# Folding the per-token score-shift sum to half the partitions, with the work split across the scalar and GpSimd engines

A Trainium2 kernel in raw Bass, reviewed for correctness before it was run.

## The reference

~~~python
import numpy as np
import jax
import jax.numpy as jnp
def _softmax(x, axis=-1):
    return jax.nn.softmax(x, axis=axis)
def _gelu(x):
    return jax.nn.gelu(x, approximate=True)
def _silu(x):
    return jax.nn.silu(x)
def _sigmoid(x):
    return jax.nn.sigmoid(x)
def _layernorm(x, axis=-1, eps=1e-05):
    m = jnp.mean(x, axis=axis, keepdims=True)
    v = jnp.var(x, axis=axis, keepdims=True)
    return (x - m) / jnp.sqrt(v + eps)
def _scatter_add(tgt, idx, src, axis=0):
    return tgt.at[idx].add(src)
def _segment_sum(src, seg, n):
    return jax.ops.segment_sum(src, seg, n)
kernel_name = 'mk_xattn_seq_d1_seqx_r2_7e8176'
def setup_inputs(seed: int=0):
    np.random.seed(seed)
    _w = jnp.asarray
    def _rec_inputs():
        import jax
        import jax.numpy as jnp
        _rk = jax.random.key(seed)
        x = -0.000125 + 0.9999 * jax.random.normal(jax.random.fold_in(_rk, 1), (16, 100, 512), jnp.float32)
        _lenS = 100 - jax.random.randint(jax.random.fold_in(_rk, 7), (16,), 0, max(1, 100 // 4) + 1, jnp.int32)
        _lenS2 = 722 - jax.random.randint(jax.random.fold_in(_rk, 8), (16,), 0, max(1, 722 // 4) + 1, jnp.int32)
        _ctx_512P = jax.random.normal(jax.random.fold_in(_rk, 11), (16, 16, 256), jnp.float32)
        _ctx_512c = jax.random.dirichlet(jax.random.fold_in(_rk, 511), 0.3 * jnp.ones((16,), jnp.float32), (16, 722))
        _ctx_512t = jnp.einsum('bsk,bkd->bsd', _ctx_512c, _ctx_512P)
        _ctx_512t = _ctx_512t * jax.lax.rsqrt(jnp.mean(jnp.square(_ctx_512t)) + 1e-12) * 0.953939
        ctx_512 = 0.000227908 + 0.99994 * (_ctx_512t + 0.3 * jax.random.normal(jax.random.fold_in(_rk, 611), (16, 722, 256), jnp.float32))
        return (x, ctx_512)
    x, ctx_512 = _rec_inputs()
    def _L0_xattn_setup():
        import jax, jax.numpy as jnp
        import numpy as np
        B, T, E = (8, 2048, 512)
        M, L = (128, 256)
        EPS = 1e-06
        key = jax.random.key(seed)
        ks = jax.random.split(key, 5)
        return {'emb': jax.random.normal(ks[0], (B, T, E), dtype=jnp.float32), 'latent': jax.random.normal(ks[1], (B, M, L), dtype=jnp.float32), 'Wq': jax.random.normal(ks[2], (E, E), dtype=jnp.float32) * (1.0 / np.sqrt(E)), 'bq': jnp.zeros((E,), dtype=jnp.float32), 'Wk': jax.random.normal(ks[3], (L, E), dtype=jnp.float32) * (1.0 / np.sqrt(L)), 'bk': jnp.zeros((E,), dtype=jnp.float32), 'Wv': jax.random.normal(ks[4], (L, E), dtype=jnp.float32) * (1.0 / np.sqrt(L)), 'bv': jnp.zeros((E,), dtype=jnp.float32), 'gamma': jnp.ones((E,), dtype=jnp.float32), 'beta': jnp.zeros((E,), dtype=jnp.float32)}
    _L0_xattn_all = _L0_xattn_setup()
    _L0_xattn_in = {k: v for k, v in _L0_xattn_all.items() if k in ('Wq', 'bq', 'Wk', 'bk', 'Wv', 'bv', 'gamma', 'beta')}
    del _L0_xattn_all
    return {'x': x, 'ctx_512': ctx_512, 'L0_xattn_Wq': _L0_xattn_in['Wq'], 'L0_xattn_bq': _L0_xattn_in['bq'], 'L0_xattn_Wk': _L0_xattn_in['Wk'], 'L0_xattn_bk': _L0_xattn_in['bk'], 'L0_xattn_Wv': _L0_xattn_in['Wv'], 'L0_xattn_bv': _L0_xattn_in['bv'], 'L0_xattn_gamma': _L0_xattn_in['gamma'], 'L0_xattn_beta': _L0_xattn_in['beta']}
def reference(x, ctx_512, L0_xattn_Wq, L0_xattn_bq, L0_xattn_Wk, L0_xattn_bk, L0_xattn_Wv, L0_xattn_bv, L0_xattn_gamma, L0_xattn_beta):
    import jax
    import jax.numpy as jnp
    def _L0_xattn_ref(emb, latent, Wq, bq, Wk, bk, Wv, bv, gamma, beta):
        import jax, jax.numpy as jnp
        import numpy as np
        B, T, E = (8, 2048, 512)
        M, L = (128, 256)
        EPS = 1e-06
        q = jnp.einsum('bte,ef->btf', emb, Wq) + bq
        k = jnp.einsum('bml,le->bme', latent, Wk) + bk
        v = jnp.einsum('bml,le->bme', latent, Wv) + bv
        scale = 1.0 / jnp.sqrt(jnp.asarray(E, dtype=q.dtype))
        w = jnp.einsum('bte,bme->btm', q, k) * scale
        w = jax.nn.softmax(w, axis=1)
        pred = jnp.einsum('btm,bme->bte', w, v)
        x = pred + emb
        mu = jnp.mean(x, axis=-1, keepdims=True)
        var = jnp.var(x, axis=-1, keepdims=True)
        return (x - mu) * jax.lax.rsqrt(var + EPS) * gamma + beta
    x = _L0_xattn_ref(x, ctx_512, L0_xattn_Wq, L0_xattn_bq, L0_xattn_Wk, L0_xattn_bk, L0_xattn_Wv, L0_xattn_bv, L0_xattn_gamma, L0_xattn_beta)
    return x
_drawn_inputs = setup_inputs
def setup_inputs(seed=0):
    import zlib
    import numpy as np
    out = dict(_drawn_inputs(seed))
    spreads = {'L0_xattn_bq': (0.0, 0.1),
     'L0_xattn_bk': (0.0, 0.1),
     'L0_xattn_bv': (0.0, 0.1),
     'L0_xattn_gamma': (1.0, 0.2),
     'L0_xattn_beta': (0.0, 0.1)}
    factors = {}
    for name, (base, spread) in spreads.items():
        noise = np.random.default_rng([zlib.crc32(name.encode()), seed]).standard_normal(out[name].shape)
        drawn = base * np.exp(spread * noise) if base else spread * noise
        out[name] = jnp.asarray(drawn.astype(out[name].dtype))
    for name, factor in factors.items():
        out[name] = (out[name] * factor).astype(out[name].dtype)
    return out
~~~

## The kernel before

This version passed the check below.

Parts that the change does not touch are left out, as marked.

~~~python
from contextlib import ExitStack
import concourse.bass as bass
from concourse import mybir
ALU = mybir.AluOpType
ACT = mybir.ActivationFunctionType
AX = mybir.AxisListType
F32 = mybir.dt.float32
F32R = mybir.dt.float32r
P = 128
EPS = 1e-6
CTX_ROWS = 722
MC_CHUNKS = 6
def xattn(nc, xT, x, ctxT, ctx, Wqk, Wv, bv, gamma, beta, out):
    B, T, E = x.shape
    L = Wv.shape[0]
    EC, LC = E // P, L // P
    M = CTX_ROWS
    MC = MC_CHUNKS
    MP = -(-M // MC)
    KT = ctxT.shape[2]
    ML = M - (MC - 1) * MP
    HALF = MC // 2
    GB = 4
    NG = B // GB
    GT = GB * T
    NT = -(-B * T // P)
    HEAD = B * T - (NT - 1) * P
    EH = EC // 2
    SCALE = float(E) ** -0.5
    assert HALF * T <= 512 and GT <= 512 and NG % 2 == 0 and B % 2 == 0
    with ExitStack() as stack:
        def sb(name, shape, dt=F32):
            return stack.enter_context(nc.sbuf_tensor(name, shape, dt))
        def ps(name, shape):
            return stack.enter_context(nc.psum_tensor(name, shape, F32))
        def sem(name):
            return stack.enter_context(nc.semaphore(name))
        WARM = 7
# ... lines 39 to 47 left out
        bb_col = sb("bb_col", [P, 1])
        wv_in = sb("wv_in", [P, LC, E])
        Wv_hi = sb("Wv_hi", [P, LC, E], F32R)
        Wv_lo = sb("Wv_lo", [P, LC, E], F32R)
        bv_rows = sb("bv_rows", [P, E])
        gamma_rows = sb("gamma_rows", [P, E])
        beta_rows = sb("beta_rows", [P, E])
        ones = sb("ones", [P, P])
        ones_r = sb("ones_r", [P, P], F32R)
        mask = sb("mask", [P, MC])
        neg_half = sb("neg_half", [P, 1])
        xT_in = sb("xT_in", [P, NG, EC, GT])
        xT_hi = sb("xT_hi", [P, 2, EC, GT], F32R)
        xT_lo = sb("xT_lo", [P, 2, EC, GT], F32R)
        xu = sb("xu", [P, 2, GT])
        xu_hi = sb("xu_hi", [P, 2, GT], F32R)
        xu_lo = sb("xu_lo", [P, 2, GT], F32R)
        G = sb("G", [P, LC, B * T])
        c_rows = sb("c_rows", [P, B * T])
        ctxT_in = sb("ctxT_in", [P, 2, KT])
        ctx_in = sb("ctx_in", [P, 2, MC, L])
        x_in = sb("x_in", [P, 2, E])
        scores = sb("scores", [P, 2, MC * T])
        negmax = sb("negmax", [P, 2, MC])
        expo = sb("expo", [P, 2, MC * T])
        expsum = sb("expsum", [P, 2, MC])
        rall = sb("rall", [P, 2, MC])
        rinv = sb("rinv", [P, 2, MC])
        prob = sb("prob", [P, 2, MC * T])
        probsum = sb("probsum", [P, B * T])
        U_lo = sb("U_lo", [P, LC, B * T], F32R)
        wsum = sb("wsum", [P, 2])
# ... lines 80 to 86 left out
        ps_w = ps("ps_w", [P, 512])
        ps_c = ps("ps_c", [P, 512])
        w_in = [sem(f"w_in{c}") for c in range(EC)]
        xT_loaded = [[sem(f"xT_loaded{g}_{h}") for h in range(2)] for g in range(NG)]
# ... lines 91 to 103 left out
        W_summed = sem("W_summed")
        wkq_step = sem("wkq_step")
        gbias_summed = sem("gbias_summed")
        Whi_set = sem("Whi_set")
        Wlo_set = sem("Wlo_set")
        u_set = sem("u_set")
        gbias_set = sem("gbias_set")
        bb_set = sem("bb_set")
        Wvhi_set = sem("Wvhi_set")
        Wvlo_set = sem("Wvlo_set")
        mask_set = sem("mask_set")
        first_xThi_set = sem("first_xThi_set")
        xThi_set = sem("xThi_set")
        xTlo_set = sem("xTlo_set")
        xu_step = sem("xu_step")
        xuhi_set = sem("xuhi_set")
        xulo_set = sem("xulo_set")
        G_summed = sem("G_summed")
        c_summed = sem("c_summed")
        G_set = sem("G_set")
        c_set = sem("c_set")
        S_done = sem("S_done")
        S_read = sem("S_read")
        negmax_set = sem("negmax_set")
        exp_done = sem("exp_done")
        rall_set = sem("rall_set")
        rinv_set = sem("rinv_set")
        prob_set = sem("prob_set")
        probsum_set = sem("probsum_set")
        U_done = sem("U_done")
        Uhi_set = sem("Uhi_set")
# ... lines 135 to 181 left out
        LAST = NT - 1
        EHALF = E // 2
# ... lines 184 to 195 left out
        def first_two(b):
            return b < 2
        def each_turn(turn, first, last=B):
            for b in range(first, last):
                turn(b, b % 2)
        def exists(b):
            return 0 <= b < B
        def wait_upper_x(engine, g, h):
            if g == 0 and h == 1:
                engine.wait_ge(first_xThi_set, 1)
            else:
                engine.wait_ge(xThi_set, 2 * g + h + (1 if g == 0 else 0))
        block = stack.enter_context(nc.Block())
        @block.sync
        def _(sp):
            for c in range(EC):
                sp.dma_start(wqk[:, c, :], Wqk[c]).then_inc(w_in[c], 16)
            def load_group(g):
                for h in range(2):
                    sp.dma_start(xT_in[:, g, h * EH:(h + 1) * EH, :],
                                 xT[g, h].rearrange("p (c t) -> p c t", t=GT)).then_inc(xT_loaded[g][h], 16)
            def load_ctxT(b, q):
                sp.dma_start(ctxT_in[:, q, 0:LC * M], ctxT[b, :, 0:LC * M]).then_inc(ctxT_loaded[q], 16)
# ... lines 219 to 263 left out
        def _(pe):
# ... lines 265 to 272 left out
            for f in range(EC):
# ... lines 274 to 279 left out
                if f < EC - 1:
# ... lines 281 to 285 left out
                    for e in blocks:
                        nc.tensor.matmul(banks[e][:, 0:L + 2], wq_lo[:, f, e * P:(e + 1) * P], wk_hi[:, f, :],
                                         start=False, stop=False)
            pe.wait_ge(wklo_set, EC)
            pe.wait_ge(wqlo_set, EC)
            for e in range(EC):
                nc.tensor.matmul(banks[e][:, 0:L + 2], wq_hi[:, EC - 1, e * P:(e + 1) * P], wk_lo[:, EC - 1, :],
                                 start=False, stop=False)
                nc.tensor.matmul(banks[e][:, 0:L + 2], wq_lo[:, EC - 1, e * P:(e + 1) * P], wk_hi[:, EC - 1, :],
                                 start=False, stop=True).then_inc(W_summed, 1)
            def bias_sums():
                pe.wait_ge(wkq_step, EC)
                for c in range(LC):
                    last = nc.tensor.matmul(ps_w[:, c:c + 1], wkq[:, (EC - 1) % 2, c * P:(c + 1) * P], ones[:, 0:1],
                                            start=True, stop=True)
                last.then_inc(gbias_summed, 1)
            def project(g):
                q = g % 2
                bank = ps_Y if q == 0 else ps_U
                if g == 1:
                    pe.wait_ge(u_set, EC)
# ... lines 307 to 309 left out
                for wpart, xpart in ((W_hi, xT_hi), (W_hi, xT_lo), (W_lo, xT_hi)):
                    for e in range(EC):
                        if xpart is xT_lo and e % EH == 0:
                            pe.wait_ge(xTlo_set, 2 * g + e // EH + 1)
                        if n < EC and e % EH == 0:
                            wait_upper_x(pe, g, e // EH)
                        if g == 0 and xpart is xT_hi:
                            pe.wait_ge(Whi_set if wpart is W_hi else Wlo_set, e + 1)
                        for c in range(LC):
                            last = nc.tensor.matmul(bank[:, c, 0:GT], wpart[:, e, c * P:(c + 1) * P],
                                                    xpart[:, q, e, :], start=(n == 0), stop=(n == 3 * EC - 1))
                        n += 1
                    if g == 1 and n == EC:
                        bias_sums()
                last.then_inc(G_summed, 1)
            def sum_shift(g):
                pe.wait_ge(xuhi_set, g + 1)
                pe.wait_ge(xulo_set, g + 1)
                if g >= 1:
                    pe.wait_ge(c_set, g)
                else:
                    pe.wait_ge(onesr_set, 1)
                nc.tensor.matmul(ps_c[:, 0:GT], ones_r[:, :], xu_hi[:, g % 2, :], start=True, stop=False)
                nc.tensor.matmul(ps_c[:, 0:GT], ones_r[:, :], xu_lo[:, g % 2, :], start=False, stop=True).then_inc(c_summed, 1)
            def scores_of(b, q):
                pe.wait_ge(ctxT_loaded[q], 8 * (b - q) + 16)
                pe.wait_ge(G_set, b // GB + 1)
                if b > 0:
                    pe.wait_ge(S_read, b)
                else:
                    pe.wait_ge(scores_zeroed, 1)
                for c in range(MC):
                    for l in range(LC):
                        last = nc.tensor.matmul(ps_scores(c)[0:rows(c), :],
                                                ctxT_in[:, q, l * M + c * MP:l * M + c * MP + rows(c)],
                                                G[:, l, bass.ds(b * T, T)], start=(l == 0), stop=(l == LC - 1))
                last.then_inc(S_done, 1)
            def weighted_ctx(b, q):
                pe.wait_ge(ctx_loaded[q], 8 * (b - q) + 16)
                pe.wait_ge(prob_set, b + 1)
                if not first_two(b):
                    pe.wait_ge(Ulo_set, b - 1)
                else:
                    pe.wait_ge(G_set, NG)
                for l in range(LC):
                    for c in range(MC):
                        last = nc.tensor.matmul(ps_U[:, q, l * T:(l + 1) * T],
                                                ctx_in[0:rows(c), q, c, l * P:(l + 1) * P],
                                                prob[0:rows(c), q, c * T:(c + 1) * T], start=(c == 0), stop=(c == MC - 1))
                last.then_inc(U_done, 1)
            def weight_sum(j):
                pe.wait_ge(probsum_set, last_batch(j) + 1)
                if j > 0:
                    pe.wait_ge(wsum_set, j)
                nc.tensor.matmul(ps_w[0:tile_rows(j), 0:1], probsum[0:MP, tokens(j)], ones[0:MP, 0:1],
                                 start=True, stop=True).then_inc(wsum_done, 1)
            def values(j):
                q = j % 2
# ... lines 368 to 377 left out
                last.then_inc(Y_done, 1)
            def turn(b, q):
                if exists(b):
                    scores_of(b, q)
# ... lines 382 to 423 left out
            for l in range(LC):
                for upart, vpart in ((U_hi, Wv_hi), (U_hi, Wv_lo), (U_lo, Wv_hi)):
                    if upart is U_lo:
                        pe.wait_ge(late_Ulo_set, l + 1)
                    else:
                        pe.wait_ge(late_Uhi_set, l + 1)
                    last = nc.tensor.matmul(ps_Y[:, 1 - LAST % 2, :], upart[:, l, tokens(LAST - 1)], vpart[:, l, :],
                                            start=(l == 0 and upart is U_hi and vpart is Wv_hi),
                                            stop=(l == LC - 1 and upart is U_lo))
            last.then_inc(Y_done, 1)
            late_U(2)
# ... lines 435 to 437 left out
            def last_values(l, h):
                for upart, vpart in ((U_hi, Wv_hi), (U_hi, Wv_lo), (U_lo, Wv_hi)):
                    if upart is U_lo:
                        pe.wait_ge(late_Ulo_set, l + 3)
                    else:
                        pe.wait_ge(late_Uhi_set, l + 3)
                    done = nc.tensor.matmul(last_Y[h], upart[:, l, tokens(LAST)], vpart[:, l, halves[h]],
                                            start=(l == 0 and upart is U_hi and vpart is Wv_hi),
                                            stop=(l == LC - 1 and upart is U_lo))
                return done
            last_values(0, 0)
# ... lines 449 to 452 left out
        def _(act):
            def upper_half(g):
                q = g % 2
                if g >= 2:
                    act.wait_ge(G_summed, g - 1)
                for h in range(1 if g == 0 else 2):
                    act.wait_ge(xT_loaded[g][h], 16)
                    nc.scalar.activation(xT_hi[:, q, h * EH:(h + 1) * EH, :], xT_in[:, g, h * EH:(h + 1) * EH, :],
                                         ACT.Copy).then_inc(xThi_set, 1)
            def take_group(g):
                bank = ps_Y if g % 2 == 0 else ps_U
                act.wait_ge(G_summed, g + 1)
                for c in range(LC):
                    last = nc.scalar.activation(G[:, c, g * GT:(g + 1) * GT], bank[:, c, 0:GT], ACT.Identity,
                                                bias=g_bias[:, c:c + 1])
                last.then_inc(G_set, 1)
            def upper_shift(g):
                act.wait_ge(xu_step, EC * (g + 1))
                if g >= 2:
                    act.wait_ge(c_summed, g - 1)
                nc.scalar.activation(xu_hi[:, g % 2, :], xu[:, (EC - 1) % 2, :], ACT.Copy).then_inc(xuhi_set, 1)
            def take_shift(g):
                act.wait_ge(c_summed, g + 1)
                nc.scalar.activation(c_rows[:, g * GT:(g + 1) * GT], ps_c[:, 0:GT], ACT.Copy).then_inc(c_set, 1)
            def exponentials(b, q):
                act.wait_ge(negmax_set, b + 1)
                if not first_two(b):
                    act.wait_ge(prob_set, b - 1)
                for c in range(MC):
                    last = nc.scalar.activation(expo[0:MP, q, c * T:(c + 1) * T], scores[0:MP, q, c * T:(c + 1) * T],
                                                ACT.Exp, bias=negmax[0:MP, q, c:c + 1],
                                                accum_out=expsum[0:MP, q, c:c + 1])
                last.then_inc(exp_done, 1)
            def upper_U(b, q):
                act.wait_ge(U_done, b + 1)
                nc.scalar.activation(U_hi[:, :, batch_tokens(b)],
                                     ps_U[:, q, 0:LC * T].rearrange("p (l t) -> p l t", t=T),
                                     ACT.Copy).then_inc(Uhi_set, 1)
            def value_bias(j):
                q, n = j % 2, tile_rows(j)
                act.wait_ge(wsum_done, j + 1)
                nc.scalar.activation(wsum[0:n, q:q + 1], ps_w[0:n, 0:1], ACT.Copy).then_inc(wsum_set, 1)
                act.wait_ge(wsum_set, j + 1)
                if j >= 2:
                    act.wait_ge(resid_set, j - 1)
                nc.scalar.activation(bvw[0:n, q, :], bv_rows[0:n, :], ACT.Copy, scale=wsum[0:n, q:q + 1]).then_inc(bvw_set, 1)
            def scale_rows(j):
                q, n = j % 2, tile_rows(j)
                act.wait_ge(centred_set, j + 1)
                act.wait_ge(rstd_set, j + 1)
                if j >= 2:
                    act.wait_ge(result_set, j - 1)
                nc.scalar.activation(scaled[0:n, q, :], centred[0:n, q, :], ACT.Copy,
                                     scale=rstd[0:n, q:q + 1]).then_inc(scaled_set, 1)
            def store(j):
                act.wait_ge(result_set, j + 1)
                act.dma_start(out_rows[tokens(j), :], result[0:tile_rows(j), j % 2, :]).then_inc(out_stored[j % 2], 16)
            def turn(b, q):
                if exists(b - 3):
                    upper_U(b - 3, 1 - q)
# ... lines 513 to 519 left out
            banks = [ps_S[:, 0, :], ps_S[:, 1, :], ps_U[:, 0, :], ps_U[:, 1, :]]
            act.wait_ge(consts_set, 1)
            nc.scalar.activation(ones_r[:, :], ones[:, :], ACT.Copy).then_inc(onesr_set, 1)
            for f in range(EC):
                act.wait_ge(w_in[f], 16)
                part = split_columns(f)
                nc.scalar.activation(wq_hi[:, f, part], wqT[:, f, part], ACT.Copy).then_inc(wqhi_set, 1)
            upper_half(0)
            for e in range(EC):
                act.wait_ge(W_summed, e + 1)
                nc.scalar.activation(W_hi[:, e, :], banks[e][:, 0:L], ACT.Copy, scale=SCALE).then_inc(Whi_set, 1)
            upper_half(1)
            act.wait_ge(gbias_summed, 1)
            nc.scalar.activation(g_bias[:, :], ps_w[:, 0:LC], ACT.Copy, scale=SCALE).then_inc(gbias_set, 1)
            act.wait_ge(gbias_set, 1)
            take_group(0)
            upper_half(2)
            upper_shift(0)
            take_group(1)
            upper_half(3)
            take_shift(0)
            exponentials(0, 0)
            take_group(2)
            upper_shift(1)
            act.wait_ge(wv_loaded, 16)
            nc.scalar.activation(Wv_hi[:, :, :], wv_in[:, :, :], ACT.Copy).then_inc(Wvhi_set, 1)
            exponentials(1, 1)
            take_group(3)
            act.wait_ge(rows_in, 48)
            upper_shift(2)
            upper_U(0, 0)
            exponentials(2, 0)
            take_shift(1)
            value_bias(0)
            exponentials(3, 1)
            turn(4, 0)
            take_shift(2)
            each_turn(turn, 5, 9)
            upper_shift(3)
            turn(9, 1)
            turn(10, 0)
            take_shift(3)
            each_turn(turn, 11)
            def late_upper(n):
                b, l = late_parts[n]
                act.wait_ge(late_U_done, n + 1)
                nc.scalar.activation(U_hi[:, l, batch_tokens(b)], ps_U[:, l, l * T:(l + 1) * T], ACT.Copy).then_inc(late_Uhi_set, 1)
            upper_U(B - 3, 1)
            value_bias(NT - 3)
            late_upper(0)
            value_bias(NT - 2)
            scale_rows(NT - 4)
            late_upper(1)
            value_bias(NT - 1)
            scale_rows(NT - 3)
            late_upper(2)
            late_upper(3)
            scale_rows(NT - 2)
            act.wait_ge(last_result_set, 1)
            act.dma_start(out_rows[tokens(LAST), halves[0]], scaled[:, LAST % 2, halves[0]]).then_inc(out_stored[LAST % 2], 16)
        @block.vector
        def _(dve):
            nc.vector.memset(ones[:, :], 1.0).then_inc(consts_set, 1)
            nc.vector.memset(neg_half[:, :], -0.5).then_inc(consts_set, 1)
            for c in range(EC):
# ... lines 585 to 588 left out
                nc.vector.tensor_tensor(wk_lo[:, c, :], wkT[:, c, :], wk_hi[:, c, :].bitcast(F32),
                                        ALU.subtract).then_inc(wklo_set, 1)
                dve.wait_ge(wqhi_set, c + 1)
                nc.vector.tensor_tensor(wq_lo[:, c, part], wqT[:, c, part], wq_hi[:, c, part].bitcast(F32),
                                        ALU.subtract).then_inc(wqlo_set, 1)
            def weigh_by_bq():
                for c in range(EC):
                    if c == 0:
                        nc.vector.tensor_scalar(wkq[:, 0, :], wkT[:, 0, :], bq_col[:, 0:1], None, ALU.mult).then_inc(wkq_step, 1)
                    else:
                        dve.wait_ge(wkq_step, c)
                        nc.vector.scalar_tensor_tensor(wkq[:, c % 2, :], wkT[:, c, :], bq_col[:, c:c + 1],
                                                       wkq[:, (c - 1) % 2, :], ALU.mult, ALU.add).then_inc(wkq_step, 1)
            banks = [ps_S[:, 0, :], ps_S[:, 1, :], ps_U[:, 0, :], ps_U[:, 1, :]]
            def lower_half(g, parts=(0, 1)):
                q = g % 2
                if g >= 2:
                    dve.wait_ge(G_summed, g - 1)
                for h in parts:
                    wait_upper_x(dve, g, h)
                    nc.vector.tensor_tensor(xT_lo[:, q, h * EH:(h + 1) * EH, :], xT_in[:, g, h * EH:(h + 1) * EH, :],
                                            xT_hi[:, q, h * EH:(h + 1) * EH, :].bitcast(F32),
                                            ALU.subtract).then_inc(xTlo_set, 1)
            def weigh_by_u(g, terms=tuple(range(EC))):
                if g >= 1 and 0 in terms:
                    dve.wait_ge(xulo_set, g)
                for e in terms:
                    if e == 0:
                        nc.vector.tensor_scalar(xu[:, 0, :], xT_in[:, g, 0, :], u_col[:, 0:1], bb_col[:, 0:1],
                                                ALU.mult, ALU.add).then_inc(xu_step, 1)
                    else:
                        dve.wait_ge(xu_step, EC * g + e)
                        nc.vector.scalar_tensor_tensor(xu[:, e % 2, :], xT_in[:, g, e, :], u_col[:, e:e + 1],
                                                       xu[:, (e - 1) % 2, :], ALU.mult, ALU.add).then_inc(xu_step, 1)
            def lower_shift(g):
                dve.wait_ge(xuhi_set, g + 1)
                if g >= 2:
                    dve.wait_ge(c_summed, g - 1)
                nc.vector.tensor_tensor(xu_lo[:, g % 2, :], xu[:, (EC - 1) % 2, :],
                                        xu_hi[:, g % 2, :].bitcast(F32), ALU.subtract).then_inc(xulo_set, 1)
            def maxima(b, q):
                dve.wait_ge(c_set, b // GB + 1)
                dve.wait_ge(S_done, b + 1)
                if not first_two(b):
                    dve.wait_ge(exp_done, b - 1)
                shift = c_rows[0:MP, bass.ds(b * T, T)].unsqueeze(1).unsqueeze(1).to_broadcast([MP, 2, HALF, T])
                nc.vector.tensor_tensor(split_chunks(scores[0:MP, q, :]),
                                        ps_S[0:MP, :, 0:HALF * T].rearrange("p b (c t) -> p b c t", t=T),
                                        shift, ALU.add).then_inc(S_read, 1)
                dve.wait_ge(S_read, b + 1)
                nc.vector.tensor_reduce(negmax[0:MP, q, :], scores[0:MP, q, :].rearrange("p (c t) -> p c t", t=T),
                                        AX.X, ALU.max, negate=True).then_inc(negmax_set, 1)
            def normaliser(b, q):
                dve.wait_ge(exp_done, b + 1)
                nc.vector.reciprocal(rall[0:MP, q, :], expsum[0:MP, q, :]).then_inc(rall_set, 1)
                dve.wait_ge(rall_set, b + 1)
                nc.vector.tensor_tensor(rinv[0:MP, q, :], rall[0:MP, q, :], mask[0:MP, :], ALU.mult).then_inc(rinv_set, 1)
            def chunk_sum(b, q):
                dve.wait_ge(prob_set, b + 1)
                nc.vector.tensor_reduce(probsum[0:MP, batch_tokens(b)], prob[0:MP, q, :].rearrange("p (c t) -> p t c", t=T),
                                        AX.X, ALU.add).then_inc(probsum_set, 1)
            def lower_U(b, q):
                dve.wait_ge(Uhi_set, b + 1)
                nc.vector.tensor_tensor(U_lo[:, :, batch_tokens(b)],
                                        ps_U[:, q, 0:LC * T].rearrange("p (l t) -> p l t", t=T),
                                        U_hi[:, :, batch_tokens(b)].bitcast(F32), ALU.subtract).then_inc(Ulo_set, 1)
            def add_residual(j):
                q, n = j % 2, tile_rows(j)
                dve.wait_ge(Y_done, j + 1)
                dve.wait_ge(resid_set, j + 1)
                nc.vector.tensor_tensor(ps_Y[0:n, q, :], ps_Y[0:n, q, :], resid[0:n, q, :], ALU.add).then_inc(y_set, 1)
            def row_stats(j):
                q, n = j % 2, tile_rows(j)
# ... lines 662 to 664 left out
            def aggregate(j):
# ... lines 666 to 668 left out
                if j >= 2:
                    dve.wait_ge(scaled_set, j - 1)
                nc.vector.tensor_scalar(vareps[0:n, q:q + 1], meanvar[0:n, q, 1:2], EPS, None, ALU.add).then_inc(vareps_set, 1)
            def centred_rows(j):
                q, n = j % 2, tile_rows(j)
                nc.vector.scalar_tensor_tensor(centred[0:n, q, :], ps_Y[0:n, q, :], meanvar[0:n, q, 0:1], gamma_rows[0:n, :],
                                               ALU.subtract, ALU.mult).then_inc(centred_set, 1)
            def centre(j):
                aggregate(j)
                centred_rows(j)
            def turn(b, q):
                j = tile_of(b - 3)
                if exists(b - 3):
# ... lines 682 to 693 left out
            for e in range(EC):
                dve.wait_ge(Whi_set, e + 1)
                nc.vector.scalar_tensor_tensor(W_lo[:, e, :], banks[e][:, 0:L], SCALE, W_hi[:, e, :].bitcast(F32),
                                               ALU.mult, ALU.subtract).then_inc(Wlo_set, 1)
            for e in range(EC):
                nc.vector.tensor_scalar(u_col[:, e:e + 1], banks[e][:, L:L + 1], SCALE, None, ALU.mult).then_inc(u_set, 1)
            weigh_by_bq()
            lower_half(1)
            dve.wait_ge(wkq_step, EC)
            nc.vector.tensor_scalar(bb_col[:, :], wkq[:, (EC - 1) % 2, L:L + 1], SCALE, None, ALU.mult).then_inc(bb_set, 1)
            dve.wait_ge(bb_set, 1)
            dve.wait_ge(u_set, EC)
            nc.vector.memset(ps_scores(MC - 1), 0.0).then_inc(scores_zeroed, 1)
            weigh_by_u(0)
            lower_half(2, (0,))
            lower_shift(0)
            lower_half(2, (1,))
            dve.wait_ge(mask_set, 2)
            dve.wait_ge(scores_zeroed, 1)
            maxima(0, 0)
            lower_half(3)
            weigh_by_u(1)
            normaliser(0, 0)
            maxima(1, 1)
            chunk_sum(0, 0)
            normaliser(1, 1)
            lower_shift(1)
            weigh_by_u(2)
            maxima(2, 0)
            lower_U(0, 0)
            lower_shift(2)
            chunk_sum(1, 1)
            maxima(3, 1)
            normaliser(2, 0)
            dve.wait_ge(rows_in, 48)
            add_residual(0)
            row_stats(0)
            centre(0)
            lower_U(1, 1)
            normaliser(3, 1)
            maxima(4, 0)
            chunk_sum(2, 0)
            add_residual(1)
            row_stats(1)
            chunk_sum(3, 1)
            centre(1)
            lower_U(2, 0)
            normaliser(4, 0)
            maxima(5, 1)
            weigh_by_u(3, (0, 1))
            chunk_sum(4, 0)
            turn(6, 0)
            weigh_by_u(3, (2,))
            turn(7, 1)
            weigh_by_u(3, (3,))
            turn(8, 0)
            turn(9, 1)
            lower_shift(3)
            each_turn(turn, 10, B - 1)
            lower_U(B - 4, 0)
            normaliser(B - 2, 0)
            maxima(B - 1, 1)
            add_residual(NT - 4)
            row_stats(NT - 4)
            chunk_sum(B - 2, 0)
            aggregate(NT - 4)
            lower_U(B - 3, 1)
            normaliser(B - 1, 1)
            centred_rows(NT - 4)
            def late_lower(n):
                b, l = late_parts[n]
                dve.wait_ge(late_Uhi_set, n + 1)
                nc.vector.tensor_tensor(U_lo[:, l, batch_tokens(b)], ps_U[:, l, l * T:(l + 1) * T],
                                        U_hi[:, l, batch_tokens(b)].bitcast(F32), ALU.subtract).then_inc(late_Ulo_set, 1)
            def centred_half(j, h, done):
                q = j % 2
                nc.vector.scalar_tensor_tensor(centred[:, q, halves[h]], ps_Y[:, q, halves[h]], meanvar[:, q, 0:1],
                                               gamma_rows[:, halves[h]], ALU.subtract, ALU.mult).then_inc(done, 1)
            def scale_and_shift(j, h, done):
                q = j % 2
                nc.vector.scalar_tensor_tensor(scaled[:, q, halves[h]], centred[:, q, halves[h]], rstd[:, q:q + 1],
                                               beta_rows[:, halves[h]], ALU.mult, ALU.add).then_inc(done, 1)
            late_lower(0)
            chunk_sum(B - 1, 1)
# ... lines 778 to 791 left out
            for h in range(2):
                dve.wait_ge(last_Y_done, h + 1)
                nc.vector.tensor_tensor(last_y[h], last_Y[h], resid[:, q, halves[h]], ALU.add).then_inc(last_y_set, 1)
            dve.wait_ge(last_y_set, 2)
            nc.vector.bn_stats(stats[:, q, :], ps_Y[:, q, :]).then_inc(stats_set, 1)
# ... lines 797 to 799 left out
            dve.wait_ge(scaled_set, NT - 2)
            nc.vector.tensor_scalar(vareps[:, q:q + 1], meanvar[:, q, 1:2], EPS, None, ALU.add).then_inc(vareps_set, 1)
            nc.vector.scalar_tensor_tensor(centred[:, q, :], ps_Y[:, q, :], meanvar[:, q, 0:1], gamma_rows[:, :],
                                           ALU.subtract, ALU.mult).then_inc(centred_set, 1)
            dve.wait_ge(centred_set, NT)
            dve.wait_ge(rstd_set, NT)
            dve.wait_ge(result_set, NT - 2)
            for h in range(2):
                scale_and_shift(LAST, h, last_result_set)
        @block.gpsimd
        def _(pool):
            nc.gpsimd.memset(mask[:, :], 1.0).then_inc(mask_set, 1)
            pool.wait_ge(mask_set, 1)
            nc.gpsimd.affine_select(out=mask[:, MC - 1:MC], in_=mask[:, MC - 1:MC], compare_op=ALU.is_ge, fill=0.0,
                                    base=ML - 1, pattern=[[0, 1]], channel_multiplier=-1).then_inc(mask_set, 1)
            def probabilities(b, q):
                pool.wait_ge(rinv_set, b + 1)
                if not first_two(b):
                    pool.wait_ge(U_done, b - 1)
                    pool.wait_ge(probsum_set, b - 1)
                nc.gpsimd.tensor_tensor(prob[0:MP, q, :].rearrange("p (c t) -> p c t", t=T),
                                        expo[0:MP, q, :].rearrange("p (c t) -> p c t", t=T),
                                        rinv[0:MP, q, :].unsqueeze(2).to_broadcast([MP, MC, T]),
                                        ALU.mult).then_inc(prob_set, 1)
            def residual(j):
                q, n = j % 2, tile_rows(j)
                pool.wait_ge(x_loaded[q], 16 * (j // 2) + 16)
                pool.wait_ge(bvw_set, j + 1)
                if j >= 2:
                    pool.wait_ge(y_set, j - 1)
                nc.gpsimd.tensor_tensor(resid[0:n, q, :], x_in[0:n, q, :], bvw[0:n, q, :], ALU.add).then_inc(resid_set, 1)
            def inverse_deviation(j):
                q, n = j % 2, tile_rows(j)
                pool.wait_ge(vareps_set, j + 1)
                nc.gpsimd.tensor_tensor(rstd[0:n, q:q + 1], vareps[0:n, q:q + 1], neg_half[0:n, :], ALU.pow).then_inc(rstd_set, 1)
            def finish(j):
                q, n = j % 2, tile_rows(j)
                pool.wait_ge(scaled_set, j + 1)
                if j >= 2:
                    pool.wait_ge(out_stored[q], 16 * (j // 2))
                nc.gpsimd.tensor_tensor(result[0:n, q, :], scaled[0:n, q, :], beta_rows[0:n, :], ALU.add).then_inc(result_set, 1)
            def turn(b, q):
                if tile_of(b - 4) is not None:
                    inverse_deviation(tile_of(b - 4))
                if tile_of(b - 3) is not None:
                    residual(tile_of(b - 3))
                if tile_of(b - 4) is not None:
                    finish(tile_of(b - 4))
                if exists(b - 1):
                    probabilities(b - 1, 1 - q)
            pool.wait_ge(mask_set, 2)
            pool.wait_ge(consts_set, 2)
            turn(1, 1)
            pool.wait_ge(Wvhi_set, 1)
            nc.gpsimd.tensor_tensor(Wv_lo[:, :, :], wv_in[:, :, :], Wv_hi[:, :, :].bitcast(F32),
                                    ALU.subtract).then_inc(Wvlo_set, 1)
            pool.wait_ge(rows_in, 48)
            each_turn(turn, 2)
            inverse_deviation(NT - 4)
            probabilities(B - 1, 1)
            residual(NT - 3)
            residual(NT - 2)
            finish(NT - 4)
            inverse_deviation(NT - 3)
            residual(NT - 1)
            inverse_deviation(NT - 2)
            finish(NT - 3)
            finish(NT - 2)
            inverse_deviation(NT - 1)
def kernel(x, ctx_512, L0_xattn_Wq, L0_xattn_bq, L0_xattn_Wk, L0_xattn_bk, L0_xattn_Wv, L0_xattn_bv,
           L0_xattn_gamma, L0_xattn_beta):
    import numpy as np
    import concourse.bacc as bacc
# ... lines 873 to 875 left out
    B, T, E = x.shape
    _, M, L = ctx.shape
    assert M == CTX_ROWS
    groups, EC = 4, E // P
    MP = -(-M // MC_CHUNKS)
    GT = B // groups * T
    xT = x.reshape(groups, GT, 2, EC // 2, P).transpose(0, 2, 4, 3, 1).reshape(groups, 2, P, EC // 2 * GT)
    pitch = -(-(L // P) * M // 64) * 64
    ctxT = np.zeros((B, P, pitch), ctx.dtype)
# ... lines 885 to 907 left out
    args = [nc.dram_tensor(n, a.shape, F32, kind="ExternalInput").ap() for n, a in arrays.items()]
    out = nc.dram_tensor("out", x.shape, F32, kind="ExternalOutput").ap()
# ... lines 910 to 912 left out
~~~

## The change

The per-token shift `c_rows` is a sum of `xu` over 128 partitions, made by a ones-matmul over a high part and a low part. For groups 1 to 3 the change adds the upper 64 partitions onto the lower 64 first. It then stores the high part in partitions 0–63 and the low part in partitions 64–127 of one tile, `xu_parts`, so one matmul replaces two. The subtraction moves from the vector engine to GpSimd, the scalar engine lifts and rounds, and group 0 keeps its short two-matmul path.

~~~diff
--- before.py
+++ after.py
@@ -59,10 +59,13 @@
         xT_in = sb("xT_in", [P, NG, EC, GT])
         xT_hi = sb("xT_hi", [P, 2, EC, GT], F32R)
         xT_lo = sb("xT_lo", [P, 2, EC, GT], F32R)
         xu = sb("xu", [P, 2, GT])
-        xu_hi = sb("xu_hi", [P, 2, GT], F32R)
-        xu_lo = sb("xu_lo", [P, 2, GT], F32R)
+        xu_hi = sb("xu_hi", [P, GT], F32R)
+        xu_lo = sb("xu_lo", [P, GT], F32R)
+        xu_fold = sb("xu_fold", [P // 2, GT])
+        xu_upper = sb("xu_upper", [P // 2, GT])
+        xu_parts = sb("xu_parts", [P, 2, GT], F32R)
         G = sb("G", [P, LC, B * T])
         c_rows = sb("c_rows", [P, B * T])
         ctxT_in = sb("ctxT_in", [P, 2, KT])
         ctx_in = sb("ctx_in", [P, 2, MC, L])
@@ -115,8 +118,11 @@
         first_xThi_set = sem("first_xThi_set")
         xThi_set = sem("xThi_set")
         xTlo_set = sem("xTlo_set")
         xu_step = sem("xu_step")
+        xu_lifted = sem("xu_lifted")
+        xu_folded = sem("xu_folded")
+        parts_lo_set = sem("parts_lo_set")
         xuhi_set = sem("xuhi_set")
         xulo_set = sem("xulo_set")
         G_summed = sem("G_summed")
         c_summed = sem("c_summed")
@@ -323,15 +329,17 @@
                         bias_sums()
                 last.then_inc(G_summed, 1)
             def sum_shift(g):
                 pe.wait_ge(xuhi_set, g + 1)
-                pe.wait_ge(xulo_set, g + 1)
                 if g >= 1:
+                    pe.wait_ge(parts_lo_set, g)
                     pe.wait_ge(c_set, g)
+                    nc.tensor.matmul(ps_c[:, 0:GT], ones_r[:, :], xu_parts[:, g % 2, :], start=True, stop=True).then_inc(c_summed, 1)
                 else:
+                    pe.wait_ge(xulo_set, 1)
                     pe.wait_ge(onesr_set, 1)
-                nc.tensor.matmul(ps_c[:, 0:GT], ones_r[:, :], xu_hi[:, g % 2, :], start=True, stop=False)
-                nc.tensor.matmul(ps_c[:, 0:GT], ones_r[:, :], xu_lo[:, g % 2, :], start=False, stop=True).then_inc(c_summed, 1)
+                    nc.tensor.matmul(ps_c[:, 0:GT], ones_r[:, :], xu_hi[:, :], start=True, stop=False)
+                    nc.tensor.matmul(ps_c[:, 0:GT], ones_r[:, :], xu_lo[:, :], start=False, stop=True).then_inc(c_summed, 1)
             def scores_of(b, q):
                 pe.wait_ge(ctxT_loaded[q], 8 * (b - q) + 16)
                 pe.wait_ge(G_set, b // GB + 1)
                 if b > 0:
@@ -466,12 +474,20 @@
                     last = nc.scalar.activation(G[:, c, g * GT:(g + 1) * GT], bank[:, c, 0:GT], ACT.Identity,
                                                 bias=g_bias[:, c:c + 1])
                 last.then_inc(G_set, 1)
             def upper_shift(g):
-                act.wait_ge(xu_step, EC * (g + 1))
-                if g >= 2:
-                    act.wait_ge(c_summed, g - 1)
-                nc.scalar.activation(xu_hi[:, g % 2, :], xu[:, (EC - 1) % 2, :], ACT.Copy).then_inc(xuhi_set, 1)
+                if g == 0:
+                    act.wait_ge(xu_step, EC)
+                    nc.scalar.activation(xu_hi[:, :], xu[:, (EC - 1) % 2, :], ACT.Copy).then_inc(xuhi_set, 1)
+                else:
+                    act.wait_ge(xu_step, EC * (g + 1))
+                    if g >= 2:
+                        act.wait_ge(xu_folded, g - 1)
+                    nc.scalar.activation(xu_upper[:, :], xu[P // 2:P, (EC - 1) % 2, :], ACT.Copy).then_inc(xu_lifted, 1)
+                    act.wait_ge(xu_folded, g)
+                    if g >= 3:
+                        act.wait_ge(c_summed, g - 1)
+                    nc.scalar.activation(xu_parts[0:P // 2, g % 2, :], xu_fold[:, :], ACT.Copy).then_inc(xuhi_set, 1)
             def take_shift(g):
                 act.wait_ge(c_summed, g + 1)
                 nc.scalar.activation(c_rows[:, g * GT:(g + 1) * GT], ps_c[:, 0:GT], ACT.Copy).then_inc(c_set, 1)
             def exponentials(b, q):
@@ -545,19 +561,18 @@
             nc.scalar.activation(Wv_hi[:, :, :], wv_in[:, :, :], ACT.Copy).then_inc(Wvhi_set, 1)
             exponentials(1, 1)
             take_group(3)
             act.wait_ge(rows_in, 48)
-            upper_shift(2)
             upper_U(0, 0)
             exponentials(2, 0)
             take_shift(1)
+            upper_shift(2)
             value_bias(0)
             exponentials(3, 1)
             turn(4, 0)
             take_shift(2)
-            each_turn(turn, 5, 9)
+            each_turn(turn, 5, 10)
             upper_shift(3)
-            turn(9, 1)
             turn(10, 0)
             take_shift(3)
             each_turn(turn, 11)
             def late_upper(n):
@@ -609,24 +624,24 @@
                     nc.vector.tensor_tensor(xT_lo[:, q, h * EH:(h + 1) * EH, :], xT_in[:, g, h * EH:(h + 1) * EH, :],
                                             xT_hi[:, q, h * EH:(h + 1) * EH, :].bitcast(F32),
                                             ALU.subtract).then_inc(xTlo_set, 1)
             def weigh_by_u(g, terms=tuple(range(EC))):
-                if g >= 1 and 0 in terms:
-                    dve.wait_ge(xulo_set, g)
+                if g == 1 and 0 in terms:
+                    dve.wait_ge(xulo_set, 1)
+                if g >= 2 and 0 in terms:
+                    dve.wait_ge(xu_folded, g - 1)
                 for e in terms:
                     if e == 0:
                         nc.vector.tensor_scalar(xu[:, 0, :], xT_in[:, g, 0, :], u_col[:, 0:1], bb_col[:, 0:1],
                                                 ALU.mult, ALU.add).then_inc(xu_step, 1)
                     else:
                         dve.wait_ge(xu_step, EC * g + e)
                         nc.vector.scalar_tensor_tensor(xu[:, e % 2, :], xT_in[:, g, e, :], u_col[:, e:e + 1],
                                                        xu[:, (e - 1) % 2, :], ALU.mult, ALU.add).then_inc(xu_step, 1)
-            def lower_shift(g):
-                dve.wait_ge(xuhi_set, g + 1)
-                if g >= 2:
-                    dve.wait_ge(c_summed, g - 1)
-                nc.vector.tensor_tensor(xu_lo[:, g % 2, :], xu[:, (EC - 1) % 2, :],
-                                        xu_hi[:, g % 2, :].bitcast(F32), ALU.subtract).then_inc(xulo_set, 1)
+            def lower_shift():
+                dve.wait_ge(xuhi_set, 1)
+                nc.vector.tensor_tensor(xu_lo[:, :], xu[:, (EC - 1) % 2, :], xu_hi[:, :].bitcast(F32),
+                                        ALU.subtract).then_inc(xulo_set, 1)
             def maxima(b, q):
                 dve.wait_ge(c_set, b // GB + 1)
                 dve.wait_ge(S_done, b + 1)
                 if not first_two(b):
@@ -705,9 +720,9 @@
             dve.wait_ge(u_set, EC)
             nc.vector.memset(ps_scores(MC - 1), 0.0).then_inc(scores_zeroed, 1)
             weigh_by_u(0)
             lower_half(2, (0,))
-            lower_shift(0)
+            lower_shift()
             lower_half(2, (1,))
             dve.wait_ge(mask_set, 2)
             dve.wait_ge(scores_zeroed, 1)
             maxima(0, 0)
@@ -716,13 +731,11 @@
             normaliser(0, 0)
             maxima(1, 1)
             chunk_sum(0, 0)
             normaliser(1, 1)
-            lower_shift(1)
             weigh_by_u(2)
             maxima(2, 0)
             lower_U(0, 0)
-            lower_shift(2)
             chunk_sum(1, 1)
             maxima(3, 1)
             normaliser(2, 0)
             dve.wait_ge(rows_in, 48)
@@ -747,9 +760,8 @@
             turn(7, 1)
             weigh_by_u(3, (3,))
             turn(8, 0)
             turn(9, 1)
-            lower_shift(3)
             each_turn(turn, 10, B - 1)
             lower_U(B - 4, 0)
             normaliser(B - 2, 0)
             maxima(B - 1, 1)
@@ -846,16 +858,36 @@
                 if tile_of(b - 4) is not None:
                     finish(tile_of(b - 4))
                 if exists(b - 1):
                     probabilities(b - 1, 1 - q)
+            def fold_shift(g):
+                pool.wait_ge(xu_step, EC * (g + 1))
+                if g >= 2:
+                    pool.wait_ge(parts_lo_set, g - 1)
+                pool.wait_ge(xu_lifted, g)
+                nc.gpsimd.tensor_tensor(xu_fold[:, :], xu[0:P // 2, (EC - 1) % 2, :], xu_upper[:, :], ALU.add).then_inc(xu_folded, 1)
+                pool.wait_ge(xu_folded, g)
+            def lower_parts(g):
+                pool.wait_ge(xuhi_set, g + 1)
+                nc.gpsimd.tensor_tensor(xu_parts[P // 2:P, g % 2, :], xu_fold[:, :],
+                                        xu_parts[0:P // 2, g % 2, :].bitcast(F32), ALU.subtract).then_inc(parts_lo_set, 1)
             pool.wait_ge(mask_set, 2)
             pool.wait_ge(consts_set, 2)
+            fold_shift(1)
             turn(1, 1)
+            lower_parts(1)
             pool.wait_ge(Wvhi_set, 1)
             nc.gpsimd.tensor_tensor(Wv_lo[:, :, :], wv_in[:, :, :], Wv_hi[:, :, :].bitcast(F32),
                                     ALU.subtract).then_inc(Wvlo_set, 1)
             pool.wait_ge(rows_in, 48)
-            each_turn(turn, 2)
+            turn(2, 0)
+            fold_shift(2)
+            lower_parts(2)
+            each_turn(turn, 3, 9)
+            fold_shift(3)
+            turn(9, 1)
+            lower_parts(3)
+            each_turn(turn, 10)
             inverse_deviation(NT - 4)
             probabilities(B - 1, 1)
             residual(NT - 3)
             residual(NT - 2)
~~~

## The check

The check is the build for the chip, then a run in the instruction-level simulator with its race detector on. The run must end, and the outputs must be finite and agree with the reference within bounds. The ways it can end:

A. it passes
B. a data race: two accesses to the same memory (SBUF, PSUM or DRAM) that nothing orders, a PSUM bank conflict among them
C. a semaphore race: a wait that different increments can meet, or an increment or clear that is not ordered with a wait and can change what the wait sees
D. deadlock or hang: instructions wait on each other for ever, whether the build finds the cycle, the simulator stops, or the run times out
E. NaN or inf turns up in an output or on the way
F. wrong values: finite, but they differ from the reference by more than the check allows
G. a read of memory that was never written or still holds another tile's data, or an access out of bounds
H. the build refuses the kernel: no space, an operand or instruction that the hardware rules do not allow, or a check of the builder such as low-precision accumulation
I. the chip stops the program with an error

## The review, before the run

Real sizes: B=16, T=100, EC=4, GT=400, NG=4, NT=13, HEAD=64.

**Buffers, found safe**
- `xu`: `weigh_by_u(g)` for g≥2 waits `xu_folded` ≥ g-1. That fold waited for `xu_step` 4g and `xu_lifted` g-1, so the DVE chain, the ACT lift and the Pool read are all finished. Group 1 still waits `xulo_set` 1.
- `xu_upper`: ACT rewrites it after `xu_folded` ≥ g-1.
- `xu_fold`: Pool rewrites it after `parts_lo_set` ≥ g-1, and `lower_parts(g-1)` had waited `xuhi_set` g, which covers the ACT read. Pool's own read-after-write has `pool.wait_ge(xu_folded, g)`, the wait the Trainium skill's GPSIMD page asks for between cores.
- `xu_parts`: the slots are 1, 0, 1. Only g=3 reuses one, and `act.wait_ge(c_summed, 2)` covers `sum_shift(1)`. Pool's write of the upper half inherits this through `xuhi_set` 4.
- `ps_c`: `c_set` ≥ g is unchanged.
- Counts: `xuhi_set` reaches 4; `xu_lifted`, `xu_folded` and `parts_lo_set` reach 3. Each has one incrementing engine.

**Shapes and numerics**
- Slices start at partition 0 or 64 with 64 rows, and each two-input operation has both inputs at partition 0.
- Pool already writes F32R for `Wv_lo`.
- The fold adds one fp32 rounding, and the hi+lo total over 128 rows is the same sum.
- SBUF grows by 3200 bytes per partition. The hidden allocations leave some doubt about space.

**Order across engines, groups 1 and 2**
- Group 1: Pool `fold_shift(1)` needs `xu_step` 8 (DVE, after `maxima(0,0)` and `lower_half(3)`) and the lift (ACT, after `take_group(2)`). Neither needs Pool's later work.
- Group 2: Pool waits after `turn(2,0)` for a lift that follows `exponentials(2,0)` and `take_shift(1)`. These need `prob_set` 1 and `parts_lo_set` 1, both already given. `residual(0)` needs `value_bias(0)`, which follows on ACT. No cycle.

**Group 3: least trust**
- Pool runs `each_turn(turn, 3, 9)`, `fold_shift(3)`, `turn(9, 1)`. The fold holds all of Pool's turn 9 behind `pool.wait_ge(xu_lifted, g)` with g=3.
- ACT now runs `each_turn(turn, 5, 10)` and only then `upper_shift(3)`. The third lift therefore comes after all of ACT's turn 9. Before the change it stood ahead of turn 9.
- So nothing in ACT's turn 9 may need Pool's turn 9.
- `exponentials(9)` needs `prob_set` 8, which Pool's turn 8 gives. `upper_U(6)` needs `prob_set` 7, also given.
- Tile 4 ends at token 64+4·128-1 = 575, in batch 5, so `tile_of(5)` is 4. Pool's turn 9 starts with `inverse_deviation(tile_of(b - 4))`, which is tile 4 and gives `rstd_set` 5.
- `scale_rows(4)` on ACT waits `act.wait_ge(rstd_set, j + 1)`, also 5. The body of ACT's `turn` is partly hidden.
- Pool's `finish(tile_of(b - 4))` waits for that scale ahead of `probabilities(b-1)`, and `exponentials(b+1)` needs those probabilities. So `scale_rows(tile_of(b-4))` sits either in ACT's turn b or at the front of turn b+1. The matching offset, turn b, is the natural pairing.
- In that case the cycle is closed. ACT turn 9 waits for `rstd_set` 5, Pool has it behind `fold_shift(3)`, and Pool waits for `xu_lifted` 3 behind ACT turn 9.
- If the scaling lags one turn, ACT's turn 9 scales tile 3, whose `rstd` comes from Pool's turn 8, and the order holds. Under that layout the old place of `upper_shift(3)` would itself have hung, which would explain the move. This is the main case for a pass.

The hidden PE order does not add a cycle. In the old code `prob_set` 3 already sat behind `residual(0)`, `value_bias(0)` and `take_shift(1)`, so `weighted_ctx(2)` must follow `sum_shift(1)`.

Chances: A 29%, B 4%, C 1%, D 56%, E 1%, F 2%, G 1%, H 5%, I 1%.

Forecast: D

## The result

The version failed with a data race.

~~~text
RaceCondition: Serialization hazard (Pool instruction with Q7 core 4 writing SBUF partitions 64-79 then Pool instruction with Q7 core 0 writing SBUF partitions 64-79): the earlier instruction is Pool instruction #9 and engine Pool is only synchronized with Pool instructions through #8 when the current instruction issues; two Q7 cores both reading, or both writing, the same 16 SBUF partitions at the same time can corrupt data and hang the Pool engine (seen on trn2 hardware). Make the Pool engine wait for the earlier instruction's completion before it issues the current one.
Earlier instruction:
I-1904 :  PL TensorTensor wait:S[rinv_set]>=1 out=[dt.float32@prob_set:[[1200, 121], [1, 600]]] in=[dt.float32@expo_set:[[1200, 121], [1, 600]], dt.float32@rinv_set:[[12, 121], [1, 6], [0, 100]]] op=AluOpType.mult  update:S[prob_set]++1
Current instruction:
I-1906 :  PL TensorTensor wait:S[xuhi_set]>=2 out=[dt.float32r@xu_parts_set+51600:[[800, 64], [1, 400]]] in=[dt.float32@xu_fold_set:[[400, 64], [1, 400]], dt.float32@xu_parts_set+400:[[800, 64], [1, 400]]] op=AluOpType.subtract  update:S[parts_lo_set]++1
~~~

## The repair

A later version passed the same check. Against the failing version:

~~~diff
--- before.py
+++ after.py
@@ -402,20 +402,21 @@
             project(3)
             turn(2, 0)
             sum_shift(1)
             pe.wait_ge(Wvhi_set, 1)
             pe.wait_ge(Wvlo_set, 1)
             turn(3, 1)
             turn(4, 0)
             sum_shift(2)
             each_turn(turn, 5, 11)
+            turn(11, 1)
             sum_shift(3)
-            each_turn(turn, 11)
+            each_turn(turn, 12)
             def late_U(n):
                 b, l = late_parts[n]
                 pe.wait_ge(ctx_loaded[b % 2], 8 * (b - b % 2) + 16)
                 pe.wait_ge(prob_set, b + 1)
                 if n < 2:
                     pe.wait_ge(Ulo_set, B - 3 + l)
                 else:
                     pe.wait_ge(late_Ulo_set, n - 1)
                 for c in range(MC):
@@ -468,27 +469,28 @@
                     nc.scalar.activation(xT_hi[:, q, h * EH:(h + 1) * EH, :], xT_in[:, g, h * EH:(h + 1) * EH, :],
                                          ACT.Copy).then_inc(xThi_set, 1)
             def take_group(g):
                 bank = ps_Y if g % 2 == 0 else ps_U
                 act.wait_ge(G_summed, g + 1)
                 for c in range(LC):
                     last = nc.scalar.activation(G[:, c, g * GT:(g + 1) * GT], bank[:, c, 0:GT], ACT.Identity,
                                                 bias=g_bias[:, c:c + 1])
                 last.then_inc(G_set, 1)
+            def lift(g):
+                act.wait_ge(xu_step, EC * (g + 1))
+                if g >= 2:
+                    act.wait_ge(xu_folded, g - 1)
+                nc.scalar.activation(xu_upper[:, :], xu[P // 2:P, (EC - 1) % 2, :], ACT.Copy).then_inc(xu_lifted, 1)
             def upper_shift(g):
                 if g == 0:
                     act.wait_ge(xu_step, EC)
                     nc.scalar.activation(xu_hi[:, :], xu[:, (EC - 1) % 2, :], ACT.Copy).then_inc(xuhi_set, 1)
                 else:
-                    act.wait_ge(xu_step, EC * (g + 1))
-                    if g >= 2:
-                        act.wait_ge(xu_folded, g - 1)
-                    nc.scalar.activation(xu_upper[:, :], xu[P // 2:P, (EC - 1) % 2, :], ACT.Copy).then_inc(xu_lifted, 1)
                     act.wait_ge(xu_folded, g)
                     if g >= 3:
                         act.wait_ge(c_summed, g - 1)
                     nc.scalar.activation(xu_parts[0:P // 2, g % 2, :], xu_fold[:, :], ACT.Copy).then_inc(xuhi_set, 1)
             def take_shift(g):
                 act.wait_ge(c_summed, g + 1)
                 nc.scalar.activation(c_rows[:, g * GT:(g + 1) * GT], ps_c[:, 0:GT], ACT.Copy).then_inc(c_set, 1)
             def exponentials(b, q):
                 act.wait_ge(negmax_set, b + 1)
@@ -550,37 +552,42 @@
             act.wait_ge(gbias_set, 1)
             take_group(0)
             upper_half(2)
             upper_shift(0)
             take_group(1)
             upper_half(3)
             take_shift(0)
             exponentials(0, 0)
             take_group(2)
-            upper_shift(1)
+            lift(1)
             act.wait_ge(wv_loaded, 16)
             nc.scalar.activation(Wv_hi[:, :, :], wv_in[:, :, :], ACT.Copy).then_inc(Wvhi_set, 1)
+            upper_shift(1)
             exponentials(1, 1)
             take_group(3)
             act.wait_ge(rows_in, 48)
+            lift(2)
             upper_U(0, 0)
             exponentials(2, 0)
             take_shift(1)
             upper_shift(2)
             value_bias(0)
             exponentials(3, 1)
             turn(4, 0)
             take_shift(2)
-            each_turn(turn, 5, 10)
+            each_turn(turn, 5, 9)
+            lift(3)
+            turn(9, 1)
             upper_shift(3)
             turn(10, 0)
+            turn(11, 1)
             take_shift(3)
-            each_turn(turn, 11)
+            each_turn(turn, 12)
             def late_upper(n):
                 b, l = late_parts[n]
                 act.wait_ge(late_U_done, n + 1)
                 nc.scalar.activation(U_hi[:, l, batch_tokens(b)], ps_U[:, l, l * T:(l + 1) * T], ACT.Copy).then_inc(late_Uhi_set, 1)
             upper_U(B - 3, 1)
             value_bias(NT - 3)
             late_upper(0)
             value_bias(NT - 2)
             scale_rows(NT - 4)
@@ -860,39 +867,42 @@
                 if exists(b - 1):
                     probabilities(b - 1, 1 - q)
             def fold_shift(g):
                 pool.wait_ge(xu_step, EC * (g + 1))
                 if g >= 2:
                     pool.wait_ge(parts_lo_set, g - 1)
                 pool.wait_ge(xu_lifted, g)
                 nc.gpsimd.tensor_tensor(xu_fold[:, :], xu[0:P // 2, (EC - 1) % 2, :], xu_upper[:, :], ALU.add).then_inc(xu_folded, 1)
                 pool.wait_ge(xu_folded, g)
-            def lower_parts(g):
+            def lower_parts(g, probs):
+                pool.wait_ge(prob_set, probs)
                 pool.wait_ge(xuhi_set, g + 1)
                 nc.gpsimd.tensor_tensor(xu_parts[P // 2:P, g % 2, :], xu_fold[:, :],
                                         xu_parts[0:P // 2, g % 2, :].bitcast(F32), ALU.subtract).then_inc(parts_lo_set, 1)
+                pool.wait_ge(parts_lo_set, g)
             pool.wait_ge(mask_set, 2)
             pool.wait_ge(consts_set, 2)
             fold_shift(1)
             turn(1, 1)
-            lower_parts(1)
+            lower_parts(1, 1)
             pool.wait_ge(Wvhi_set, 1)
             nc.gpsimd.tensor_tensor(Wv_lo[:, :, :], wv_in[:, :, :], Wv_hi[:, :, :].bitcast(F32),
                                     ALU.subtract).then_inc(Wvlo_set, 1)
             pool.wait_ge(rows_in, 48)
             turn(2, 0)
             fold_shift(2)
-            lower_parts(2)
+            lower_parts(2, 2)
             each_turn(turn, 3, 9)
             fold_shift(3)
             turn(9, 1)
-            lower_parts(3)
-            each_turn(turn, 10)
+            turn(10, 0)
+            lower_parts(3, 10)
+            each_turn(turn, 11)
             inverse_deviation(NT - 4)
             probabilities(B - 1, 1)
             residual(NT - 3)
             residual(NT - 2)
             finish(NT - 4)
             inverse_deviation(NT - 3)
             residual(NT - 1)
             inverse_deviation(NT - 2)
             finish(NT - 3)
~~~

## Which parts matter

Each of these was run through the same check:

- only the part of the repair at lines 411 to 412 (from `sum_shift(3)`) of the failing version: failed with a data race, as before
- only the part of the repair at lines 477 to 485 (from `def upper_shift(g):`) of the failing version: deadlocked ("DeadlockException: Deadlock detected! / simulate(): machine quiescent with 26 timeline(s) still parked — deadlock: /   core 0 I-1098: parked on SemWait { wait: SyncWait { sync_type: semaphore, id: 145, ant_name: Some("xu_folded"), wait_mode: sem_ge_imm, wait_value: Some(1), wait_reg: None }, receive_overhead_ns: 8 }")
- the repair without its part at lines 411 to 412 (from `sum_shift(3)`) of the failing version: passed the check
- the repair without its part at lines 559 to 565 (from `upper_shift(1)`) of the failing version: deadlocked ("DeadlockException: Deadlock detected! / simulate(): machine quiescent with 26 timeline(s) still parked — deadlock: /   core 0 I-1098: parked on SemWait { wait: SyncWait { sync_type: semaphore, id: 145, ant_name: Some("xu_folded"), wait_mode: sem_ge_imm, wait_value: Some(1), wait_reg: None }, receive_overhead_ns: 8 }")

## Why

**The fault.** `lower_parts` is a GpSimd instruction whose output sits 64 partitions above its inputs. It writes `xu_parts[P // 2:P, g % 2, :]` from `xu_fold[:, :]` and `xu_parts[0:P // 2, g % 2, :]`. The tool's message assigns its output partitions 64-79 to Q7 core 0. For an ordinary instruction starting at partition 0, those partitions are written by core 4.

The first call comes straight after `turn(1, 1)`, whose last act is `probabilities(0, 0)`. That writes `prob[0:MP, ...]` with MP = ceil(722/6) = 121, so its core 4 writes partitions 64-79.

The two printed instructions can be identified:
- I-1904 waits `rinv_set` >= 1 and writes `prob` at offset 0 over 121 partitions. That is `probabilities(0, 0)`.
- I-1906 waits `xuhi_set` >= 2 and writes `xu_parts` at offset 51600 = 64·800 + 400, which is partition 64, slot 1. That is `lower_parts(1)`.

Between them Pool has no wait on `prob_set`. The only wait is `pool.wait_ge(xuhi_set, g + 1)`. ACT raises it in `upper_shift(1)` after `xu_folded` reaches 1, and the fold stands before `probabilities(0, 0)` in Pool's order. So core 0 may finish its share of the product and begin writing partitions 64-79 of `xu_parts` while core 4 is still writing partitions 64-79 of `prob`. The tensors and bytes differ. The hazard is two cores writing the same 16 partitions at once.

**What removes it.** The new first line of `lower_parts`, `pool.wait_ge(prob_set, probs)`, holds Pool until the preceding probabilities are complete. The values fit: `probabilities(b)` brings `prob_set` to b+1, and the latest call is b = 0, 1 and 9, giving 1, 2 and 10. `probabilities` is the last instruction of Pool's `turn`.

The new last line, `pool.wait_ge(parts_lo_set, g)`, closes the mirror case. After `lower_parts(1)` comes the full-width `Wv_lo` subtraction, and `pool.wait_ge(Wvhi_set, 1)` does not order its core 4 against core 0 of `lower_parts`. Both waits are for real completion, so they cure the overlap and do not merely silence the check.

**What has nothing to do with it.** Moving `sum_shift(3)` on PE is not the cure: alone it still raced, and the repair without it passed.

Splitting out `lift` adds no order between `probabilities` and `lower_parts`. The two deadlocked runs only show that the parts of this split need each other:
- With the split of `upper_shift` alone, `lift` is called nowhere. ACT parks in `upper_shift(1)` on `xu_folded`. Pool's `fold_shift(1)` waits for `xu_lifted`, which nothing raises.
- Without the part at 559 to 565, the only remaining `lift` call is `lift(3)`, later on ACT than the parked `upper_shift(1)`.

**Not settled.** The two Pool waits were not run alone, nor each without the other. For the race alone they are the candidate, with `lower_parts(3)` left after `turn(9, 1)` and given 9 (not run). The race stopped the failing version at group 1, so no run shows whether a group 3 deadlock stood behind it. Whether moving `lift(3)` and `lower_parts(3)` was necessary is therefore open too. For group 2, `fold_shift(2)` ends in its own completion wait just before `lower_parts(2)`. Whether that wait already covered `probabilities(1, 1)` was not tested.

## On a chip

Yes, by the tool's own message: two Q7 cores writing the same 16 partitions at once "can corrupt data and hang the Pool engine (seen on trn2 hardware)". The Trainium skill's GPSIMD Engine Reference supports the premise that a core starts the next Pool instruction without waiting for the other cores, but it does not describe this write-against-write harm. No chip run is shown.

## The review in hindsight

The gap is at a line under "Shapes and numerics" that is true as far as it goes: "Slices start at partition 0 or 64 with 64 rows, and each two-input operation has both inputs at partition 0." It compared the inputs with each other and never compared the output's start with them. `lower_parts` reads partitions 0–63 and writes 64–127, so its cores leave their own partitions.

The review had a neighbouring rule in hand, on a read after another core's write, and applied it only to `xu_fold`: "the wait the Trainium skill's GPSIMD page asks for between cores". There the fold writes partitions 0–63 and `lower_parts` reads the same ones, so no core crosses over.

The instruction just before `lower_parts(1)` was not examined. The printed code shows `turn(1, 1)` ending in `probabilities`, which writes `prob[0:MP, ...]`, with no wait on `prob_set` after it. That was a reason to put B above 4%. The exact ban on two cores writing the same partitions, even at different bytes, appears only in the tool's message.

The forecast D rested on an admitted guess about ACT's `turn`. The run stopped before group 3 and neither confirms nor refutes it.

## What to carry to other kernels

When a GpSimd instruction's output starts at a different partition from its inputs, work out which Q7 core reads and writes which 16 partitions and compare that with the Pool instructions before and after it that no completion wait separates from it. Program order on Pool does not order the cores, and the clash counts even when the tensors differ. Check that a completion wait on the preceding Pool instruction stands before the shifted one, and one on the shifted instruction before the next Pool instruction. A wait on another engine's semaphore helps only if that increment is itself ordered after the completion of the Pool instruction in question.
